# Extra result-free tensor-engine matmuls, full-height and half-height, between the first two slots' projections

A Trainium2 kernel in raw Bass, reviewed for correctness before it was run.

## The reference

~~~python
import numpy as np
import jax
import jax.numpy as jnp
def _softmax(x, axis=-1):
    return jax.nn.softmax(x, axis=axis)
def _gelu(x):
    return jax.nn.gelu(x, approximate=True)
def _silu(x):
    return jax.nn.silu(x)
def _sigmoid(x):
    return jax.nn.sigmoid(x)
def _layernorm(x, axis=-1, eps=1e-05):
    m = jnp.mean(x, axis=axis, keepdims=True)
    v = jnp.var(x, axis=axis, keepdims=True)
    return (x - m) / jnp.sqrt(v + eps)
def _scatter_add(tgt, idx, src, axis=0):
    return tgt.at[idx].add(src)
def _segment_sum(src, seg, n):
    return jax.ops.segment_sum(src, seg, n)
kernel_name = 'mk_hybrid_d1_jaxref_r8_bd0821'
def setup_inputs(seed: int=0):
    np.random.seed(seed)
    _w = jnp.asarray
    def _L0_attn_a_setup():
        import jax, jax.numpy as jnp
        import numpy as np
        N_HEADS = 32
        N_KV_HEADS = 8
        DIM = 512
        HEAD_DIM = DIM // N_HEADS
        N_REP = N_HEADS // N_KV_HEADS
        ROPE_THETA = 10000.0
        def _apply_rope(x):
            seq = x.shape[2]
            hd = x.shape[-1]
            inv_freq = 1.0 / ROPE_THETA ** (jnp.arange(0, hd, 2, dtype=jnp.float32) / hd)
            angles = jnp.arange(seq, dtype=jnp.float32)[:, None] * inv_freq[None, :]
            cos = jnp.cos(angles)[None, None]
            sin = jnp.sin(angles)[None, None]
            x1 = x[..., 0::2]
            x2 = x[..., 1::2]
            r1 = x1 * cos - x2 * sin
            r2 = x1 * sin + x2 * cos
            return jnp.stack([r1, r2], axis=-1).reshape(x.shape)
        key = jax.random.key(seed)
        k1, k2, k3 = jax.random.split(key, 3)
        bs, seq = (1, 256)
        x = jax.random.normal(k1, (bs, seq, DIM), dtype=jnp.float32)
        w_qkv = jax.random.normal(k2, (DIM, HEAD_DIM * (N_HEADS + 2 * N_KV_HEADS)), dtype=jnp.float32) * 0.02
        w_o = jax.random.normal(k3, (N_HEADS * HEAD_DIM, DIM), dtype=jnp.float32) * 0.02
        return {'x': x, 'w_qkv': w_qkv, 'w_o': w_o}
    _L0_attn_a_in = _L0_attn_a_setup()
    def _L0_attn_b_setup():
        import jax, jax.numpy as jnp
        import numpy as np
        DIM = 512
        N_HEADS = 32
        N_KV_HEADS = 8
        HEAD_DIM = DIM // N_HEADS
        N_REP = N_HEADS // N_KV_HEADS
        THETA = 10000.0
        B, S = (4, 128)
        def _rope_cos_sin(seq_len):
            freqs = 1.0 / THETA ** (jnp.arange(0, HEAD_DIM, 2, dtype=jnp.float32) / HEAD_DIM)
            t = jnp.arange(seq_len, dtype=jnp.float32)
            ang = jnp.outer(t, freqs)
            return (jnp.cos(ang), jnp.sin(ang))
        def _apply_rope(x, cos, sin):
            xr = x[..., 0::2]
            xi = x[..., 1::2]
            c = cos[None, :, None, :]
            s = sin[None, :, None, :]
            out_r = xr * c - xi * s
            out_i = xr * s + xi * c
            return jnp.stack([out_r, out_i], axis=-1).reshape(x.shape)
        key = jax.random.key(seed)
        ks = jax.random.split(key, 5)
        sc = 1.0 / np.sqrt(DIM).astype(np.float32)
        x = jax.random.normal(ks[0], (B, S, DIM), jnp.float32)
        wq = jax.random.normal(ks[1], (DIM, N_HEADS * HEAD_DIM), jnp.float32) * sc
        wk = jax.random.normal(ks[2], (DIM, N_KV_HEADS * HEAD_DIM), jnp.float32) * sc
        wv = jax.random.normal(ks[3], (DIM, N_KV_HEADS * HEAD_DIM), jnp.float32) * sc
        wo = jax.random.normal(ks[4], (N_HEADS * HEAD_DIM, DIM), jnp.float32) * sc
        return {'x': x, 'wq': wq, 'wk': wk, 'wv': wv, 'wo': wo}
    _L0_attn_b_in = _L0_attn_b_setup()
    def _L0_ffn_setup():
        import jax, jax.numpy as jnp
        import numpy as np
        B, S, D_IN, D_OUT = (2, 256, 512, 512)
        E, K, R = (8, 2, 16)
        SCALING = 32.0 / 16.0
        key = jax.random.key(seed)
        ks = jax.random.split(key, 6)
        x = jax.random.normal(ks[0], (B, S, D_IN), dtype=jnp.float32)
        gate_w = jax.random.normal(ks[1], (E, D_IN), dtype=jnp.float32) * 0.02
        base_w = jax.random.normal(ks[2], (D_OUT, D_IN), dtype=jnp.float32) * 0.02
        base_b = jax.random.normal(ks[3], (D_OUT,), dtype=jnp.float32) * 0.02
        lora_A = jax.random.normal(ks[4], (E, R, D_IN), dtype=jnp.float32) * 0.02
        lora_B = jax.random.normal(ks[5], (E, D_OUT, R), dtype=jnp.float32) * 0.02
        return {'x': x, 'gate_w': gate_w, 'base_w': base_w, 'base_b': base_b, 'lora_A': lora_A, 'lora_B': lora_B}
    _L0_ffn_in = _L0_ffn_setup()
    _d = {'L0_attn_a_x': _L0_attn_a_in['x'], 'L0_attn_a_w_qkv': _L0_attn_a_in['w_qkv'], 'L0_attn_a_w_o': _L0_attn_a_in['w_o'], 'L0_attn_b_wq': _L0_attn_b_in['wq'], 'L0_attn_b_wk': _L0_attn_b_in['wk'], 'L0_attn_b_wv': _L0_attn_b_in['wv'], 'L0_attn_b_wo': _L0_attn_b_in['wo'], 'L0_ffn_gate_w': _L0_ffn_in['gate_w'], 'L0_ffn_base_w': _L0_ffn_in['base_w'], 'L0_ffn_base_b': _L0_ffn_in['base_b'], 'L0_ffn_lora_A': _L0_ffn_in['lora_A'], 'L0_ffn_lora_B': _L0_ffn_in['lora_B']}
    _x0 = _d['L0_attn_a_x']
    _d['L0_attn_a_x'] = jax.random.normal(jax.random.fold_in(jax.random.key(seed), 1), (8, 256, 512), dtype=_x0.dtype)
    del _x0
    return _d
def reference(L0_attn_a_x, L0_attn_a_w_qkv, L0_attn_a_w_o, L0_attn_b_wq, L0_attn_b_wk, L0_attn_b_wv, L0_attn_b_wo, L0_ffn_gate_w, L0_ffn_base_w, L0_ffn_base_b, L0_ffn_lora_A, L0_ffn_lora_B):
    def _L0_attn_a_ref(x, w_qkv, w_o):
        import jax, jax.numpy as jnp
        import numpy as np
        N_HEADS = 32
        N_KV_HEADS = 8
        DIM = 512
        HEAD_DIM = DIM // N_HEADS
        N_REP = N_HEADS // N_KV_HEADS
        ROPE_THETA = 10000.0
        def _apply_rope(x):
            seq = x.shape[2]
            hd = x.shape[-1]
            inv_freq = 1.0 / ROPE_THETA ** (jnp.arange(0, hd, 2, dtype=jnp.float32) / hd)
            angles = jnp.arange(seq, dtype=jnp.float32)[:, None] * inv_freq[None, :]
            cos = jnp.cos(angles)[None, None]
            sin = jnp.sin(angles)[None, None]
            x1 = x[..., 0::2]
            x2 = x[..., 1::2]
            r1 = x1 * cos - x2 * sin
            r2 = x1 * sin + x2 * cos
            return jnp.stack([r1, r2], axis=-1).reshape(x.shape)
        bs, seq, _ = x.shape
        qkv = x @ w_qkv
        q_sz = N_HEADS * HEAD_DIM
        kv_sz = N_KV_HEADS * HEAD_DIM
        xq = qkv[..., :q_sz].reshape(bs, seq, N_HEADS, HEAD_DIM).transpose(0, 2, 1, 3)
        xk = qkv[..., q_sz:q_sz + kv_sz].reshape(bs, seq, N_KV_HEADS, HEAD_DIM).transpose(0, 2, 1, 3)
        xv = qkv[..., q_sz + kv_sz:].reshape(bs, seq, N_KV_HEADS, HEAD_DIM).transpose(0, 2, 1, 3)
        xq = _apply_rope(xq)
        xk = _apply_rope(xk)
        keys = jnp.repeat(xk, N_REP, axis=1)
        values = jnp.repeat(xv, N_REP, axis=1)
        scale = 1.0 / jnp.sqrt(jnp.float32(HEAD_DIM))
        scores = jnp.einsum('bhsd,bhtd->bhst', xq, keys) * scale
        causal = jnp.tril(jnp.ones((seq, seq), dtype=bool))[None, None]
        scores = jnp.where(causal, scores, -jnp.inf)
        probs = jax.nn.softmax(scores, axis=-1)
        out = jnp.einsum('bhst,bhtd->bhsd', probs, values)
        out = out.transpose(0, 2, 1, 3).reshape(bs, seq, N_HEADS * HEAD_DIM)
        return out @ w_o
    def _L0_attn_b_ref(x, wq, wk, wv, wo):
        import jax, jax.numpy as jnp
        import numpy as np
        DIM = 512
        N_HEADS = 32
        N_KV_HEADS = 8
        HEAD_DIM = DIM // N_HEADS
        N_REP = N_HEADS // N_KV_HEADS
        THETA = 10000.0
        B, S = (4, 128)
        def _rope_cos_sin(seq_len):
            freqs = 1.0 / THETA ** (jnp.arange(0, HEAD_DIM, 2, dtype=jnp.float32) / HEAD_DIM)
            t = jnp.arange(seq_len, dtype=jnp.float32)
            ang = jnp.outer(t, freqs)
            return (jnp.cos(ang), jnp.sin(ang))
        def _apply_rope(x, cos, sin):
            xr = x[..., 0::2]
            xi = x[..., 1::2]
            c = cos[None, :, None, :]
            s = sin[None, :, None, :]
            out_r = xr * c - xi * s
            out_i = xr * s + xi * c
            return jnp.stack([out_r, out_i], axis=-1).reshape(x.shape)
        bsz, seq_len, _ = x.shape
        q = (x @ wq).reshape(bsz, seq_len, N_HEADS, HEAD_DIM)
        k = (x @ wk).reshape(bsz, seq_len, N_KV_HEADS, HEAD_DIM)
        v = (x @ wv).reshape(bsz, seq_len, N_KV_HEADS, HEAD_DIM)
        cos, sin = _rope_cos_sin(seq_len)
        q = _apply_rope(q, cos, sin)
        k = _apply_rope(k, cos, sin)
        k = jnp.repeat(k, N_REP, axis=2)
        v = jnp.repeat(v, N_REP, axis=2)
        scores = jnp.einsum('bqhd,bkhd->bhqk', q, k) / np.float32(np.sqrt(HEAD_DIM))
        mask = jnp.triu(jnp.full((seq_len, seq_len), -jnp.inf, dtype=scores.dtype), k=1)
        scores = scores + mask
        attn = jax.nn.softmax(scores.astype(jnp.float32), axis=-1).astype(q.dtype)
        out = jnp.einsum('bhqk,bkhd->bqhd', attn, v).reshape(bsz, seq_len, N_HEADS * HEAD_DIM)
        return out @ wo
    def _L0_ffn_ref(x, gate_w, base_w, base_b, lora_A, lora_B):
        import jax, jax.numpy as jnp
        import numpy as np
        B, S, D_IN, D_OUT = (2, 256, 512, 512)
        E, K, R = (8, 2, 16)
        SCALING = 32.0 / 16.0
        gate_logits = jnp.einsum('bsd,ed->bse', x, gate_w)
        weights, selected = jax.lax.top_k(gate_logits, K)
        weights = jax.nn.softmax(weights.astype(jnp.float32), axis=2).astype(x.dtype)
        result = jnp.einsum('bsd,od->bso', x, base_w) + base_b
        w_full = jnp.sum(jax.nn.one_hot(selected, E, dtype=x.dtype) * weights[..., None], axis=2)
        low = jnp.einsum('bsd,erd->ebsr', x, lora_A)
        lora_out = jnp.einsum('ebsr,eor,bse->bso', low, lora_B, w_full)
        result = result + SCALING * lora_out
        return result
    x = L0_attn_a_x
    x = x + _L0_attn_a_ref(_layernorm(x, axis=-1), L0_attn_a_w_qkv, L0_attn_a_w_o)
    x = x + _L0_ffn_ref(_layernorm(x, axis=-1), L0_ffn_gate_w, L0_ffn_base_w, L0_ffn_base_b, L0_ffn_lora_A, L0_ffn_lora_B)
    x = x + _L0_attn_b_ref(_layernorm(x, axis=-1), L0_attn_b_wq, L0_attn_b_wk, L0_attn_b_wv, L0_attn_b_wo)
    x = x + _L0_ffn_ref(_layernorm(x, axis=-1), L0_ffn_gate_w, L0_ffn_base_w, L0_ffn_base_b, L0_ffn_lora_A, L0_ffn_lora_B)
    return x
_drawn_inputs = setup_inputs
def setup_inputs(seed=0):
    import zlib
    import numpy as np
    out = dict(_drawn_inputs(seed))
    spreads = {}
    factors = {}
    for name, (base, spread) in spreads.items():
        noise = np.random.default_rng([zlib.crc32(name.encode()), seed]).standard_normal(out[name].shape)
        drawn = base * np.exp(spread * noise) if base else spread * noise
        out[name] = jnp.asarray(drawn.astype(out[name].dtype))
    for name, factor in factors.items():
        out[name] = (out[name] * factor).astype(out[name].dtype)
    return out
~~~

## The kernel before

This version passed the check below.

Parts that the change does not touch are left out, as marked.

~~~python
from contextlib import ExitStack
import concourse.bass as bass
from concourse import mybir
F32 = mybir.dt.float32
F32R = mybir.dt.float32r
U32 = mybir.dt.uint32
ALU = mybir.AluOpType
ACT = mybir.ActivationFunctionType
AX = mybir.AxisListType
P = 128
D = 512
NT = 16
NB = 8
NL = 2
SLOTS = NL * NB
LAST = 2 * SLOTS - 1
RING = 15
XR = 5
EPS = 1e-5
LOWEST = -3e38
SEMS = """axn oxn fxn at ft ah fh al fl nba nbf nga ngf nea nef npa npf nca ncf q0 q1 q2 qe0 qe1 qe2 sw0 sw1 sw2 rc0 rc1 rc2 rs0 rs1
rs2 ra0 ra1 ra2 rh0 rh1 rh2 rl0 rl1 rl2 vt ve st0 st1 st2 st3 sa m mz ml mt mc md0 md1 b ex sel pq pv oe0 oe1 xc
# ... lines 23 to 32 left out
def hybrid_block_kernel(nc, x_in, wqa, woa, wqb, wob, wg, wb, wl, bias_in, trig_in, kmask_in, krow_in, iden_in,
                        mask_in, iota_in, sums, mid, out):
    with ExitStack() as ctx:
        def sb(name, shape, dt):
            return ctx.enter_context(nc.sbuf_tensor(name, shape, dt))
        def pb(name, shape):
            return ctx.enter_context(nc.psum_tensor(name, shape, F32))
        X = sb("X", [P, 2 * XR, D], F32)
        Wst = sb("Wst", [P, 1536], F32)
        WQh = sb("WQh", [P, 4, 768], F32R)
        WQl = sb("WQl", [P, 4, 768], F32R)
        WOh = sb("WOh", [P, 4, D], F32R)
        WOl = sb("WOl", [P, 4, D], F32R)
        WG = sb("WG", [P, 4, 272], F32R)
# ... lines 47 to 51 left out
        XH = sb("XH", [P, 4, D], F32R)
        XL = sb("XL", [P, 4, D], F32R)
        Qf = sb("Qf", [P, 6, 256], F32)
        Qs = sb("Qs", [P, 5, 256], F32)
        R = sb("R", [P, 9, 256], F32R)
        Rh = sb("Rh", [P, 4, 256], F32R)
        QK = sb("QK", [P, 4, 1536], F32R)
        V = sb("V", [P, 2, 2, 8, 32], F32)
        PT = sb("PT", [P, RING, 512], F32)
        EF = sb("EF", [P, 2, 2, 2, 128], F32)
        ND = sb("ND", [P, 2, 2, 2, 128], F32)
        Lc = sb("Lc", [P, 128], F32)
        OH = sb("OH", [P, 4, 2, 128], F32R)
        OL = sb("OL", [P, 4, 2, 128], F32R)
# ... lines 66 to 68 left out
        mv = sb("mv", [P, 2, 2, 2], F32)
        ve_ = sb("ve", [P, 2, 2], F32)
        rs = sb("rs", [P, 2, 2], F32)
        nme = sb("nme", [P, 2, 2], F32)
# ... lines 73 to 83 left out
        LH = sb("LH", [P, 256], F32R)
        LL = sb("LL", [P, 256], F32R)
# ... lines 86 to 96 left out
        SA = [pb(f"SA{i}", [P, 512]) for i in range(2)]
        SB = [pb(f"SB{i}", [P, 512]) for i in range(2)]
        T = [pb(f"T{i}", [P, 512]) for i in range(4)]
        S = {name: ctx.enter_context(nc.semaphore("s_" + name)) for name in SEMS.split()}
        def cols(dram, c, n):
            return dram[c * P:(c + 1) * P, 0:n]
        NL_ = Qs[:, 0:4, :].rearrange("p (o q) (j t) -> p o q j t", o=2, j=2)
        wch = [(cols(wqa, c, 768), WQh[:, c, :], WQl[:, c, :], 768) for c in range(4)]
        wch += [(cols(woa, c, D), WOh[:, c, :], WOl[:, c, :], D) for c in range(4)]
        wch += [(cols(wg, c, 136), WG[:, c, 0:136], WG[:, c, 136:272], 136) for c in range(4)]
        wch += [(cols(wb, c, D), WBh[:, c, :], WBl[:, c, :], D) for c in range(4)]
        wch += [(cols(wl, 0, D), WLh[:, :], WLl[:, :], D)]
        wch += [(cols(wqb, c, 768), WQh[:, c, :], WQl[:, c, :], 768) for c in range(4)]
        wch += [(cols(wob, c, D), WOh[:, c, :], WOl[:, c, :], D) for c in range(4)]
        PTf = PT[:, :, :].rearrange("p a b -> p (a b)")
# ... lines 112 to 269 left out
            e.dma_start(bias[:, :], bias_in).then_inc(S["c_bias"], 16)
            e.dma_start(iota[:, :], iota_in).then_inc(S["c_iota"], 16)
            st(4, 1); st(4, 0); st(4, 2)
            st(5, 1); st(5, 0); st(5, 2); xc(0); st(6, 0); st(6, 2); st(6, 1); rd(0); sw(2, 2)
            sw(2, 0); rr(0); st(7, 0); st(7, 1); st(7, 2); sw(2, 1); xc(1); rd(1); rr(1); st(8, 1); st(9, 1)
            st(8, 0); st(9, 0); st(8, 2); st(9, 2); xc(2); st(10, 0); st(10, 2); st(10, 1); sw(3, 2); rd(2)
            rr(2); st(11, 0); st(11, 1); st(11, 2); sw(3, 0); xc(3); rd(3); sw(3, 1); rr(3); st(12, 1); store(0)
            store(1); st(13, 1); st(12, 0); xl(5); st(13, 0); st(12, 2); st(13, 2); xc(4); st(14, 0); st(14, 2)
            st(14, 1); rd(4); sw(4, 2); rr(4); st(15, 0); st(15, 1); st(15, 2); sw(4, 0); xc(5); rd(5)
            st(16, 1); rr(5); sw(4, 1); store(2); store(3); st(17, 1); xl(6); st(16, 0); st(17, 0); st(16, 2)
            for s in range(4, 12):
                xc(2 * s - 2); st(4 * s + 1, 2); st(4 * s + 2, 0)
                if s == 9:
                    wd(24)
                rd(2 * s - 2)
                if s == 6:
                    wd(17)
                if s == 6:
                    wd(18)
                rr(2 * s - 2); st(4 * s + 2, 2); sw(s + 1, 2); st(4 * s + 2, 1); st(4 * s + 3, 0)
                st(4 * s + 3, 1); st(4 * s + 3, 2); sw(s + 1, 0); xc(2 * s - 1)
                if s == 6:
                    wd(19)
                rd(2 * s - 1)
                if s == 6:
                    wd(20)
                sw(s + 1, 1); rr(2 * s - 1); store(2 * s - 4)
                if s == 8:
                    wd(21)
                store(2 * s - 3)
                if s == 8:
                    wd(22)
                if s == 8:
                    wd(23)
                st(4 * s + 4, 1); st(4 * s + 5, 1); xl(s + 3); st(4 * s + 4, 0); st(4 * s + 4, 2)
                st(4 * s + 5, 0)
            st(49, 2); xc(22); st(50, 0); st(50, 2); st(50, 1); rd(22); sw(13, 2); rr(22); st(51, 0); st(51, 1)
            st(51, 2); sw(13, 0); xc(23); rd(23); rr(23); sw(13, 1); st(52, 1); store(20); store(21); st(53, 1)
            xl(15); st(52, 0); st(53, 0); st(52, 2); st(53, 2); xc(24); st(54, 0); st(54, 2); st(54, 1); rd(24)
            sw(14, 2); rr(24); st(55, 0); st(55, 1); st(55, 2); sw(14, 0); xc(25); rd(25); sw(14, 1); rr(25)
            st(56, 1); store(22); store(23); st(57, 1); st(56, 0); st(57, 0); st(56, 2); st(57, 2); xc(26)
            st(58, 0); st(58, 2); st(58, 1); rd(26); sw(15, 2); rr(26); st(59, 0); st(59, 1); st(59, 2)
            sw(15, 0); xc(27); rd(27); rr(27); sw(15, 1); st(60, 1); store(24); store(25); st(61, 1); st(60, 0)
            st(61, 0); st(60, 2); st(61, 2); xc(28); st(62, 0); st(62, 2); st(62, 1); rd(28); rr(28); st(63, 0)
            st(63, 1); st(63, 2); xc(29); rd(29); store(26); rr(29); store(27); xc(30); rd(30); rr(30); xq(31, 0); xq(31, 1)
            store(28); store(29); store(30); store(31)
            for i in range(4):
                w.wait_ge(S[f"out{i}"], 16 * (2 * NT // 4))
        @block.tensor
        def _(e):
            w = Waits(e)
            def front(c, n, t, free):
                w.wait_ge(S[c + "xn"], n + 1)
                w.wait_ge(S["c_id"], 16)
                if free[0]:
                    w.wait_ge(S[free[0]], free[1] + 1)
                for k in range(4):
                    ins = e.transpose(t[:, k * P:(k + 1) * P], xn[:, int(c == "f"), k * P:(k + 1) * P], iden[:, :])
                ins.then_inc(S[c + "t"], 1)
            def warm(n, c=256, t=SB[1]):
                w.wait_ge(S["vinit"], 1)
                for i in range(n):
                    e.matmul(t[:, 0:c], V[:, 0, 0, 0:4, :].rearrange("p g d -> p (g d)"),
                             V[:, :, :, :, :].rearrange("p s o g d -> p (s o g d)")[:, 0:c], start=True, stop=True,
                             skip_group_check=True)
            def qkv(s, b, k, t, free=("", 0)):
                weight(w, k if s < NB else 17 + k)
                w.wait_ge(S["al"], 2 * s + 2)
                if free[0]:
                    w.wait_ge(S[free[0]], free[1] + 1)
                for i in range(2):
                    o = t[:, i * 256:(i + 1) * 256]
                    r = slice(2, 4) if s == 1 else slice(0, 2)
                    xh, xl = XH[:, r, k * P:(k + 1) * P], XL[:, r, k * P:(k + 1) * P]
                    c = slice((2 * b + i) * P, (2 * b + i + 1) * P)
                    e.matmul(o, WQh[:, k, c], xh, start=(k == 0 and i == 0), stop=False, skip_group_check=True)
                    e.matmul(o, WQh[:, k, c], xl, start=False, stop=False, skip_group_check=True)
                    ins = e.matmul(o, WQl[:, k, c], xh, start=False, stop=(k == 3), skip_group_check=True)
                if k == 3:
                    ins.then_inc(S[f"q{b}"], 1)
            def vT(s, t, free):
                w.wait_ge(S["qe2"], s + 1)
                if free[0]:
                    w.wait_ge(S[free[0]], free[1] + 1)
                for q in range(2):
                    ins = e.transpose(t[:, q * P:(q + 1) * P], Qf[:, 5, q * P:(q + 1) * P], iden[:, :])
                ins.then_inc(S["vt"], 1)
            def A(p, i):
                s, gg = divmod(p, 4)
                k = 6 * p + i
                w.wait_ge(S[f"st{gg}"], 48 * (s + 1))
                w.wait_ge(S["m"], k - 1)
                t = SA[k % 2]
                if i >= 2:
                    e.matmul(t[:, :], queries(p, 96)[:, i - 2, 1, :], QK[0:96, gg, 1024:1536], start=True, stop=True,
                             skip_group_check=True).then_inc(S["sa"], 1)
                    return
                for j in range(2):
                    ins = e.matmul(t[:, j * 256:(j + 1) * 256].rearrange("p (a k) -> p a k", a=2),
                                   queries(p, 96)[:, 2 * i + j, 0, :], keys(p, 96)[:, :, 0, :], start=True, stop=True,
                                   skip_group_check=True)
                ins.then_inc(S["sa"], 1)
            def M2(p, t, free):
                w.wait_ge(S["m"], 6 * p + 6)
                w.wait_ge(S["mz"], 1)
                if free[0]:
                    w.wait_ge(S[free[0]], free[1] + 1)
                e.transpose(t[:, 0:128], nm[:, p % 2, :, :].rearrange("p r m -> p (r m)"), iden[:, :]).then_inc(S["mt"], 1)
            def B(u, i):
                p, k = u // 2, 3 * u + i
                w.wait_ge(S[f"md{p % 2}"], 32 * (p // 2 + 1))
                w.wait_ge(S["kr"], 4)
                w.wait_ge(S["ex"], k - 1)
                e.matmul(SB[k % 2][:, :].rearrange("p (j q) -> p j q", j=4), keys(p, 100)[:, u % 2, i // 2, :],
                         queries(p, 100)[:, :, min(i, 1), :], start=True, stop=True,
                         skip_group_check=True).then_inc(S["b"], 1)
            def PV(h, t0, free0, t1, free1):
                s, G = divmod(h, 2)
                w.wait_ge(S["ex"], 12 * h + 12)
                w.wait_ge(S["sel"], 8 * h + 8)
                w.wait_ge(S["ve"], s + 1)
                w.wait_ge(S["vinit"], 1)
                for free in (free0, free1):
                    if free[0]:
                        w.wait_ge(S[free[0]], free[1] + 1)
                for i in range(3):
                    for c in range(4):
                        u = 4 * h + c
                        ins = e.matmul((t0 if i == 0 else t1)[32 * c:32 * c + 32, :], V[:, s % 2, i // 2, 4 * G + c, :],
                                       PT[:, (3 * u + i) % RING, :], start=(i < 2), stop=(i != 1), skip_group_check=True)
                    if i == 0:
                        ins.then_inc(S["pq"], 1)
                ins.then_inc(S["pv"], 1)
            def oM(n, k, t, free=("", 0)):
                weight(w, 4 + k if n < NT else 21 + k)
                if n // 2 == SLOTS - 1 and k > 1:
                    w.wait_ge(S["nlo"], n % 2 + 1)
                else:
                    w.wait_ge(S["ol"], 2 * (n // 2) + 1 + k // 2)
                if free[0]:
                    w.wait_ge(S[free[0]], free[1] + 1)
                h, low = OH[:, k, n % 2, :], OL[:, k, n % 2, :]
                e.matmul(t[:, :], h, WOh[:, k, :], start=(k == 0), stop=False, skip_group_check=True)
                e.matmul(t[:, :], h, WOl[:, k, :], start=False, stop=False, skip_group_check=True)
                ins = e.matmul(t[:, :], low, WOh[:, k, :], start=False, stop=(k == 3), skip_group_check=True)
                if k == 3:
                    ins.then_inc(S["om"], 1)
            def fA(n, k, t, free=("", 0)):
                weight(w, 8 + k)
                w.wait_ge(S["fl"], n + 1)
                if free[0]:
                    w.wait_ge(S[free[0]], free[1] + 1)
                e.matmul(t[:, 0:272], XH[:, 2 + n % 2, k * P:(k + 1) * P], WG[:, k, :], start=(k == 0), stop=False,
                         skip_group_check=True)
                ins = e.matmul(t[:, 136:272], XL[:, 2 + n % 2, k * P:(k + 1) * P], WG[:, k, 0:136], start=False,
                               stop=(k == 3), skip_group_check=True)
                if k == 3:
                    ins.then_inc(S["fA"], 1)
            def fB(n, k, t, free=("", 0)):
                weight(w, 12 + k)
                w.wait_ge(S["fl"], n + 1)
                if free[0]:
                    w.wait_ge(S[free[0]], free[1] + 1)
                xh, xl = XH[:, 2 + n % 2, k * P:(k + 1) * P], XL[:, 2 + n % 2, k * P:(k + 1) * P]
                e.matmul(t[:, :], xh, WBh[:, k, :], start=(k == 0), stop=False, skip_group_check=True)
                e.matmul(t[:, :], xh, WBl[:, k, :], start=False, stop=False, skip_group_check=True)
                ins = e.matmul(t[:, :], xl, WBh[:, k, :], start=False, stop=False, skip_group_check=True)
                if k == 3:
                    ins.then_inc(S["fb"], 1)
            def fW(s, t, free):
                w.wait_ge(S["lw"], s + 1)
                if free[0]:
                    w.wait_ge(S[free[0]], free[1] + 1)
                for i in range(2):
                    ins = e.transpose(t[:, i * P:(i + 1) * P], glo[:, i, 0:128], iden[:, :])
                ins.then_inc(S["wt"], 1)
            def fC(n, t):
                weight(w, 16)
                w.wait_ge(S["ll"], n // 2 + 1)
                i = n % 2
                e.matmul(t[:, :], LH[:, i * P:(i + 1) * P], WLh[:, :], start=False, stop=False, skip_group_check=True)
                e.matmul(t[:, :], LH[:, i * P:(i + 1) * P], WLl[:, :], start=False, stop=False, skip_group_check=True)
                e.matmul(t[:, :], LL[:, i * P:(i + 1) * P], WLh[:, :], start=False, stop=True,
                         skip_group_check=True).then_inc(S["fC"], 1)
            warm(5); front("a", 0, T[2], ("", -1)); warm(1); front("a", 1, T[3], ("", -1)); warm(2)
            qkv(0, 2, 0, T[3], ("al", 1)); qkv(0, 2, 1, T[3]); qkv(0, 0, 0, T[0], ("", -1)); qkv(0, 2, 2, T[3])
            qkv(0, 2, 3, T[3]); qkv(0, 0, 1, T[0]); qkv(0, 0, 2, T[0]); vT(0, T[2], ("al", 0)); qkv(0, 0, 3, T[0])
            front("a", 2, T[3], ("qe2", 0)); qkv(0, 1, 0, T[1], ("", -1)); qkv(0, 1, 1, T[1]); qkv(0, 1, 2, T[1])
            qkv(0, 1, 3, T[1]); front("a", 3, T[2], ("ve", 0)); warm(2); qkv(1, 2, 0, T[3], ("al", 2))
            qkv(1, 2, 1, T[3]); qkv(1, 2, 2, T[3]); qkv(1, 2, 3, T[3]); qkv(1, 0, 0, T[0], ("qe0", 0))
            qkv(1, 0, 1, T[0]); qkv(1, 0, 2, T[0]); qkv(1, 0, 3, T[0]); qkv(1, 1, 0, T[1], ("qe1", 0))
            qkv(1, 1, 1, T[1]); warm(1); A(0, 0); A(0, 1); qkv(1, 1, 2, T[1]); A(0, 2); A(0, 3); qkv(1, 1, 3, T[1]); A(0, 4)
            warm(1); A(0, 5); warm(1); A(1, 0); M2(0, T[2], ("al", 3)); warm(1); A(1, 1); warm(1)
            A(1, 2); warm(1); A(1, 3); front("a", 4, T[2], ("ml", 0)); warm(1, 128); A(1, 4)
            warm(1); A(1, 5); warm(1); A(2, 0); M2(1, T[0], ("qe0", 1)); A(2, 1); warm(2); B(0, 0); B(0, 1)
            vT(1, T[2], ("al", 4)); front("a", 5, T[3], ("qe2", 1)); B(0, 2); A(2, 2)
            B(1, 0); A(2, 3); B(1, 1); A(2, 4); B(1, 2); A(2, 5); A(3, 0); M2(2, T[1], ("qe1", 1)); B(2, 0)
            B(2, 1); A(3, 1); B(2, 2); B(3, 0); A(3, 2); A(3, 3); B(3, 1); A(3, 4); B(3, 2)
            qkv(2, 0, 0, T[0], ("ml", 1)); B(4, 0); A(3, 5); B(4, 1); qkv(2, 0, 1, T[0]); qkv(2, 0, 2, T[0])
            B(4, 2); M2(3, T[3], ("al", 5)); B(5, 0); PV(0, T[1], ("ml", 2), T[2], ("ve", 1)); B(5, 1)
            qkv(2, 2, 0, T[3], ("ml", 3)); qkv(2, 2, 1, T[3]); A(4, 0); A(4, 1); qkv(2, 2, 2, T[3]); B(5, 2)
            qkv(2, 2, 3, T[3]); B(6, 0); A(4, 2); B(6, 1); A(4, 3); qkv(2, 0, 3, T[0]); B(6, 2)
            qkv(2, 1, 0, T[1], ("oe0", 0)); A(4, 4); A(4, 5); B(7, 0); B(7, 1); qkv(2, 1, 1, T[1]); A(5, 0)
            B(7, 2); M2(4, T[2], ("oe1", 0)); A(5, 1); qkv(2, 1, 2, T[1]); qkv(2, 1, 3, T[1]); A(5, 2); A(5, 3)
            PV(1, T[0], ("qe0", 2), T[2], ("ml", 4)); A(5, 4); A(5, 5); B(8, 0); A(6, 0); B(8, 1); A(6, 1)
            vT(2, T[2], ("oe1", 1)); B(8, 2); A(6, 2); M2(5, T[0], ("oe0", 1)); B(9, 0); A(6, 3)
            front("a", 6, T[2], ("ve", 2)); A(6, 4); B(9, 1); oM(1, 0, T[0], ("ml", 5)); B(9, 2); A(6, 5)
            A(7, 0); oM(1, 1, T[0]); B(10, 0); M2(6, T[1], ("qe1", 2)); A(7, 1); B(10, 1); B(10, 2)
            oM(0, 0, T[1], ("ml", 6)); B(11, 0); A(7, 2); oM(0, 1, T[1]); A(7, 3); B(11, 1); A(7, 4); B(11, 2)
            front("a", 7, T[3], ("qe2", 2)); A(7, 5); B(12, 0); B(12, 1); B(12, 2); oM(0, 2, T[1])
            oM(0, 3, T[1]); oM(1, 2, T[0]); M2(7, T[3], ("al", 7)); B(13, 0); oM(1, 3, T[0])
            PV(2, T[1], ("ox", 0), T[2], ("al", 6)); B(13, 1); qkv(3, 2, 0, T[3], ("ml", 7)); qkv(3, 2, 1, T[3])
            A(8, 0); A(8, 1); qkv(3, 0, 0, T[0], ("ox", 1)); B(13, 2); qkv(3, 2, 2, T[3]); qkv(3, 2, 3, T[3])
            B(14, 0); A(8, 2); B(14, 1); A(8, 3); front("f", 0, T[1], ("oe0", 2)); qkv(3, 0, 1, T[0]); B(14, 2)
            A(8, 4); qkv(3, 0, 2, T[0]); A(8, 5); B(15, 0); front("f", 1, T[3], ("qe2", 3)); A(9, 0); B(15, 1)
            fA(0, 0, T[1], ("fl", 0)); fA(0, 1, T[1]); M2(8, T[2], ("oe1", 2)); A(9, 1); B(15, 2)
            fA(0, 2, T[1]); fA(0, 3, T[1]); qkv(3, 0, 3, T[0]); A(9, 2); fB(0, 0, T[3], ("fl", 1)); A(9, 3)
            fA(1, 0, T[1], ("fg", 0)); fA(1, 1, T[1]); fA(1, 2, T[1]); fA(1, 3, T[1]); A(9, 4)
            PV(3, T[0], ("qe0", 3), T[2], ("ml", 8)); A(9, 5); B(16, 0); fB(0, 1, T[3]); A(10, 0); B(16, 1)
            qkv(3, 1, 0, T[1], ("fg", 1)); B(16, 2); qkv(3, 1, 1, T[1]); A(10, 1); M2(9, T[0], ("oe0", 3))
            vT(3, T[2], ("oe1", 3)); A(10, 2); B(17, 0); fB(0, 2, T[3]); B(17, 1); A(10, 3); qkv(3, 1, 2, T[1])
            A(10, 4); B(17, 2); qkv(3, 1, 3, T[1]); fW(0, T[2], ("ve", 3)); fB(0, 3, T[3])
            fB(1, 0, T[0], ("ml", 9)); A(10, 5); B(18, 0); fB(1, 1, T[0]); fC(0, T[3]); M2(10, T[1], ("qe1", 3))
            B(18, 1); B(18, 2); front("a", 8, T[2], ("ll", 0)); A(11, 0); A(11, 1); fB(1, 2, T[0]); B(19, 0)
            fB(1, 3, T[0]); fC(1, T[0]); B(19, 1); A(11, 2); oM(2, 0, T[1], ("ml", 10)); B(19, 2)
            oM(2, 1, T[1]); A(11, 3); A(11, 4); oM(3, 0, T[0], ("fx", 1)); B(20, 0)
            front("a", 9, T[3], ("fx", 0)); A(11, 5); B(20, 1); oM(2, 2, T[1]); oM(3, 1, T[0]); oM(2, 3, T[1])
            B(20, 2); oM(3, 2, T[0]); M2(11, T[3], ("al", 9)); B(21, 0); PV(4, T[1], ("ox", 2), T[2], ("al", 8))
            oM(3, 3, T[0]); B(21, 1); qkv(4, 2, 0, T[3], ("ml", 11)); qkv(4, 2, 1, T[3]); A(12, 0); B(21, 2)
            A(12, 1); qkv(4, 0, 0, T[0], ("ox", 3)); qkv(4, 2, 2, T[3]); qkv(4, 2, 3, T[3]); B(22, 0); A(12, 2)
            B(22, 1); A(12, 3); front("f", 2, T[1], ("oe0", 4)); qkv(4, 0, 1, T[0]); A(12, 4); B(22, 2)
            A(12, 5); qkv(4, 0, 2, T[0]); B(23, 0); front("f", 3, T[3], ("qe2", 4)); A(13, 0)
            M2(12, T[2], ("oe1", 4)); A(13, 1); B(23, 1); fA(2, 0, T[1], ("fl", 2)); fA(2, 1, T[1]); B(23, 2)
            fA(2, 2, T[1]); fA(2, 3, T[1]); qkv(4, 0, 3, T[0]); A(13, 2); fB(2, 0, T[3], ("fl", 3)); A(13, 3)
            fA(3, 0, T[1], ("fg", 2)); fA(3, 1, T[1]); fA(3, 2, T[1]); fA(3, 3, T[1]); A(13, 4); A(13, 5)
            PV(5, T[0], ("qe0", 4), T[2], ("ml", 12)); A(14, 0); B(24, 0); fB(2, 1, T[3]); B(24, 1)
            qkv(4, 1, 0, T[1], ("fg", 3)); B(24, 2); qkv(4, 1, 1, T[1]); A(14, 1); M2(13, T[0], ("oe0", 5))
            vT(4, T[2], ("oe1", 5)); A(14, 2); B(25, 0); fB(2, 2, T[3]); B(25, 1); A(14, 3); qkv(4, 1, 2, T[1])
            A(14, 4); B(25, 2); qkv(4, 1, 3, T[1]); fW(1, T[2], ("ve", 4)); fB(2, 3, T[3])
            fB(3, 0, T[0], ("ml", 13)); A(14, 5); B(26, 0); fB(3, 1, T[0]); fC(2, T[3])
            M2(14, T[1], ("qe1", 4)); B(26, 1); B(26, 2); front("a", 10, T[2], ("ll", 1)); A(15, 0); A(15, 1)
            fB(3, 2, T[0]); B(27, 0); fB(3, 3, T[0]); fC(3, T[0]); B(27, 1); A(15, 2)
            oM(4, 0, T[1], ("ml", 14)); B(27, 2); oM(4, 1, T[1]); A(15, 3); A(15, 4); oM(5, 0, T[0], ("fx", 3))
            B(28, 0); front("a", 11, T[3], ("fx", 2)); A(15, 5); B(28, 1); oM(4, 2, T[1]); oM(5, 1, T[0])
            oM(4, 3, T[1]); B(28, 2); oM(5, 2, T[0]); M2(15, T[3], ("al", 11)); B(29, 0)
            PV(6, T[1], ("ox", 4), T[2], ("al", 10)); oM(5, 3, T[0]); B(29, 1); qkv(5, 2, 0, T[3], ("ml", 15))
            qkv(5, 2, 1, T[3]); A(16, 0); B(29, 2); A(16, 1)
            for s in range(4, 12):
                qkv(s + 1, 0, 0, T[0], ("ox", 2 * s - 3)); qkv(s + 1, 2, 2, T[3]); qkv(s + 1, 2, 3, T[3])
                B(8 * s - 2, 0); A(4 * s, 2); B(8 * s - 2, 1); A(4 * s, 3)
                front("f", 2 * s - 4, T[1], ("oe0", 2 * s - 2)); qkv(s + 1, 0, 1, T[0]); A(4 * s, 4)
                B(8 * s - 2, 2); A(4 * s, 5); qkv(s + 1, 0, 2, T[0]); B(8 * s - 1, 0)
                front("f", 2 * s - 3, T[3], ("qe2", s + 1)); A(4 * s + 1, 0)
                M2(4 * s, T[2], ("oe1", 2 * s - 2)); A(4 * s + 1, 1); B(8 * s - 1, 1)
# ... lines 524 to 532 left out
                B(8 * s + 1, 1); A(4 * s + 2, 3); qkv(s + 1, 1, 2, T[1]); A(4 * s + 2, 4); B(8 * s + 1, 2)
                qkv(s + 1, 1, 3, T[1]); fW(s - 2, T[2], ("ve", s + 1)); fB(2 * s - 4, 3, T[3])
                fB(2 * s - 3, 0, T[0], ("ml", 4 * s + 1)); A(4 * s + 2, 5); B(8 * s + 2, 0); fC(2 * s - 4, T[3])
                fB(2 * s - 3, 1, T[0]); M2(4 * s + 2, T[1], ("qe1", s + 1)); B(8 * s + 2, 1); B(8 * s + 2, 2)
# ... lines 537 to 542 left out
                oM(2 * s - 2, 2, T[1]); oM(2 * s - 1, 1, T[0]); oM(2 * s - 2, 3, T[1]); B(8 * s + 4, 2)
                oM(2 * s - 1, 2, T[0]); M2(4 * s + 3, T[3], ("al", 2 * s + 5)); B(8 * s + 5, 0)
                PV(2 * s, T[1], ("ox", 2 * s - 2), T[2], ("al", 2 * s + 4)); oM(2 * s - 1, 3, T[0])
                B(8 * s + 5, 1); qkv(s + 2, 2, 0, T[3], ("ml", 4 * s + 3)); qkv(s + 2, 2, 1, T[3])
                A(4 * s + 4, 0); B(8 * s + 5, 2); A(4 * s + 4, 1)
# ... lines 548 to 556 left out
            B(97, 1); A(50, 3); qkv(13, 1, 2, T[3]); A(50, 4); B(97, 2); qkv(13, 1, 3, T[3])
            fW(10, T[0], ("ve", 13)); fB(20, 3, T[2]); fB(21, 0, T[1], ("ml", 49)); A(50, 5); B(98, 0)
            fB(21, 1, T[1]); fC(20, T[2]); B(98, 1); B(98, 2); M2(50, T[3], ("qe1", 13))
            front("a", 28, T[0], ("ll", 10)); A(51, 0); A(51, 1); fB(21, 2, T[1]); B(99, 0); fB(21, 3, T[1])
            fC(21, T[1]); B(99, 1); A(51, 2); oM(22, 0, T[2], ("fx", 20)); B(99, 2); oM(22, 1, T[2]); A(51, 3)
            A(51, 4); oM(23, 0, T[3], ("ml", 50)); B(100, 0); front("a", 29, T[0], ("al", 28)); A(51, 5)
            B(100, 1); oM(22, 2, T[2]); oM(23, 1, T[3]); oM(22, 3, T[2]); B(100, 2); oM(23, 2, T[3])
            M2(51, T[1], ("fx", 21)); B(101, 0); PV(24, T[0], ("al", 29), T[2], ("ox", 22)); oM(23, 3, T[3])
            B(101, 1); qkv(14, 2, 0, T[1], ("ml", 51)); qkv(14, 2, 1, T[1]); A(52, 0); B(101, 2); A(52, 1)
            qkv(14, 0, 0, T[0], ("oe0", 24)); qkv(14, 2, 2, T[1]); qkv(14, 2, 3, T[1]); B(102, 0); A(52, 2)
# ... lines 567 to 574 left out
            B(105, 0); fB(22, 2, T[2]); B(105, 1); A(54, 3); qkv(14, 1, 2, T[1]); A(54, 4); B(105, 2)
            qkv(14, 1, 3, T[1]); fW(11, T[3], ("ve", 14)); fB(22, 3, T[2]); fB(23, 0, T[0], ("ml", 53))
            A(54, 5); B(106, 0); fB(23, 1, T[0]); fC(22, T[2]); B(106, 1); B(106, 2); M2(54, T[1], ("qe1", 14))
            front("a", 30, T[3], ("ll", 11)); A(55, 0); A(55, 1); fB(23, 2, T[0]); B(107, 0); fB(23, 3, T[0])
            fC(23, T[0]); B(107, 1); A(55, 2); oM(24, 0, T[2], ("fx", 22)); B(107, 2); oM(24, 1, T[2]); A(55, 3)
            A(55, 4); oM(25, 0, T[1], ("ml", 54)); B(108, 0); front("a", 31, T[3], ("al", 30)); A(55, 5)
            B(108, 1); oM(24, 2, T[2]); oM(25, 1, T[1]); oM(24, 3, T[2]); B(108, 2); oM(25, 2, T[1])
            M2(55, T[0], ("fx", 23)); B(109, 0); PV(26, T[3], ("al", 31), T[2], ("ox", 24)); oM(25, 3, T[1])
            B(109, 1); qkv(15, 2, 0, T[0], ("ml", 55)); qkv(15, 2, 1, T[0]); A(56, 0); B(109, 2); A(56, 1)
            qkv(15, 0, 0, T[3], ("oe0", 26)); qkv(15, 2, 2, T[0]); qkv(15, 2, 3, T[0]); B(110, 0); A(56, 2)
# ... lines 585 to 592 left out
            B(113, 0); fB(24, 2, T[2]); B(113, 1); A(58, 3); qkv(15, 1, 2, T[0]); A(58, 4); B(113, 2)
            qkv(15, 1, 3, T[0]); fW(12, T[1], ("ve", 15)); fB(24, 3, T[2]); fB(25, 0, T[3], ("ml", 57))
            A(58, 5); B(114, 0); fB(25, 1, T[3]); fC(24, T[2]); B(114, 1); B(114, 2); M2(58, T[0], ("qe1", 15))
            A(59, 0); A(59, 1); fB(25, 2, T[3]); B(115, 0); fB(25, 3, T[3]); fC(25, T[3]); B(115, 1); A(59, 2)
# ... lines 597 to 612 left out
            M2(63, T[3], ("ml", 62)); B(125, 0); B(125, 1); PV(30, T[1], ("fx", 27), T[2], ("ox", 28)); oM(29, 3, T[0])
            warm(1, t=SA[0]); B(125, 2); warm(1, t=SA[0]); B(126, 0); warm(2, t=SA[0]); front("f", 28, T[3], ("ml", 63))
            B(126, 1); warm(1, t=SA[0]); B(126, 2); B(127, 0); warm(1, t=SA[0]); B(127, 1)
            B(127, 2); fA(28, 0, T[0], ("ox", 29)); fA(28, 1, T[0]); fA(28, 2, T[0]); fA(28, 3, T[0])
            PV(31, T[1], ("oe0", 30), T[3], ("fl", 28)); front("f", 29, T[0], ("fg", 28))
# ... lines 618 to 628 left out
        def _(e):
# ... lines 630 to 647 left out
            def qe(s, b, t):
# ... lines 649 to 653 left out
                copy(Qf[:, 2 * b:2 * b + 2, :].rearrange("p c t -> p (c t)"), t[:, :]).then_inc(S[f"qe{b}"], 1)
            def ve(s, t):
                w.wait_ge(S["vt"], s + 1)
                w.wait_ge(S["pv"], 2 * s - 2)
                w.wait_ge(S["vinit"], 1)
                copy(V[:, s % 2, :, :, 0:32:2],
                     t[:, 0:256].rearrange("p (q g d) -> p q g d", q=2, d=16)).then_inc(S["ve"], 1)
            def rh(s, b):
                w.wait_ge(S[f"ra{b}"], s + 1)
# ... lines 663 to 683 left out
            def ex(u, i):
# ... lines 685 to 690 left out
                else:
                    w.wait_ge(S["wlp"], k - 5)
                e.activation(PT[:, k % RING, :], SB[k % 2][:, :], ACT.Exp, scale=0.25).then_inc(S["ex"], 1)
            def oe(h, q, t):
                w.wait_ge(S["pv" if q else "pq"], h + 1)
# ... lines 696 to 756 left out
            norm("a", 0); wh(0); norm("a", 1); high("a", 0, T[2]); high("a", 1, T[3]); wh(1); wh(2); wh(3)
            qe(0, 2, T[3]); wh(4); norm("a", 2); ve(0, T[2]); qe(0, 0, T[0]); high("a", 2, T[3]); norm("a", 3)
            rh(0, 2); qe(0, 1, T[1]); high("a", 3, T[2]); wh(5); rh(0, 0); wh(6); wh(7); rh(0, 1); qe(1, 2, T[3]); wh(12)
            wh(13); wh(14); qe(1, 0, T[0]); wh(15); wh(16); norm("a", 4); krows(); qe(1, 1, T[1]); mc(0, T[2])
            mr(0); high("a", 4, T[2]); norm("a", 5); mc(1, T[0]); ex(0, 0); mr(1); ex(0, 1); ve(1, T[2]); ex(0, 2)
            rh(1, 2); ex(1, 0); wh(8); wh(9); wh(10); wh(11)
            ex(1, 1); ex(1, 2)
# ... lines 764 to 766 left out
            ex(6, 2); ex(7, 0); ex(7, 1); ex(7, 2); mc(4, T[2]); qe(2, 1, T[1]); mr(4); oh(0); oe(1, 1, T[2])
            ex(8, 0); oe(1, 0, T[0]); ex(8, 1); ve(2, T[2]); mc(5, T[0]); ex(8, 2); ex(9, 0); mr(5); rh(2, 2)
            ex(9, 1); ex(9, 2); rh(2, 0); ex(10, 0); mc(6, T[1]); ex(10, 1); high("a", 6, T[2]); mr(6)
            ex(10, 2); ex(11, 0); norm("a", 7); ex(11, 1); oh(1); ex(11, 2); high("a", 7, T[3]); ex(12, 0)
# ... lines 771 to 773 left out
            fe(0, T[1]); mr(8); qe(3, 0, T[0]); fe(1, T[1]); oh(2); gate_exp(0); oe(3, 1, T[2]); gw(0)
            ex(16, 0); oe(3, 0, T[0]); ex(16, 1); ex(16, 2); rh(3, 2); ve(3, T[2]); mc(9, T[0]); ex(17, 0)
            ex(17, 1); mr(9); ex(17, 2); qe(3, 1, T[1]); lora_high(0, T[2]); rh(3, 0); ex(18, 0); mc(10, T[1])
            ex(18, 1); ex(18, 2); mr(10); high("a", 8, T[2]); ex(19, 0); norm("a", 9); oh(3); ex(19, 1)
# ... lines 778 to 781 left out
            fe(3, T[1]); gate_exp(1); oe(5, 1, T[2]); gw(1); ex(24, 0); oe(5, 0, T[0]); ex(24, 1); ex(24, 2)
            rh(4, 2); ve(4, T[2]); mc(13, T[0]); ex(25, 0); rh(4, 0); mr(13); ex(25, 1); ex(25, 2)
            lora_high(1, T[2]); qe(4, 1, T[1]); ex(26, 0); mc(14, T[1]); ex(26, 1); ex(26, 2); mr(14)
            high("a", 10, T[2]); ex(27, 0); oh(5); ex(27, 1); norm("a", 11); ex(27, 2); ex(28, 0)
            high("a", 11, T[3]); ex(28, 1); rh(4, 1); ex(28, 2); mc(15, T[3]); mr(15); oe(6, 0, T[1])
            oe(6, 1, T[2]); ex(29, 0); ex(29, 1)
            for s in range(4, 12):
# ... lines 789 to 802 left out
                oe(2 * s - 1, 1, T[2]); ex(8 * s, 0); oe(2 * s - 1, 0, T[0]); ex(8 * s, 1); ex(8 * s, 2)
                ve(s + 1, T[2]); mc(4 * s + 1, T[0]); ex(8 * s + 1, 0); mr(4 * s + 1); rh(s + 1, 2)
                if s == 6:
                    wh(17)
# ... lines 807 to 822 left out
            fe(20, T[0]); mr(48); qe(13, 0, T[1]); oh(22); fe(21, T[3]); gate_exp(10); oe(23, 1, T[1]); gw(10)
            ex(96, 0); oe(23, 0, T[0]); ex(96, 1); ex(96, 2); rh(13, 2); ve(13, T[0]); mc(49, T[1]); ex(97, 0)
            rh(13, 0); mr(49); ex(97, 1); ex(97, 2); lora_high(10, T[0]); qe(13, 1, T[3]); ex(98, 0); ex(98, 1)
            mc(50, T[3]); ex(98, 2); high("a", 28, T[0]); mr(50); ex(99, 0); oh(23); ex(99, 1); norm("a", 29)
# ... lines 827 to 830 left out
            oh(24); fe(23, T[1]); gate_exp(11); oe(25, 1, T[0]); gw(11); ex(104, 0); oe(25, 0, T[3]); ex(104, 1)
            ex(104, 2); rh(14, 2); ve(14, T[3]); mc(53, T[0]); ex(105, 0); rh(14, 0); ex(105, 1); mr(53)
            ex(105, 2); lora_high(11, T[3]); qe(14, 1, T[1]); ex(106, 0); ex(106, 1); mc(54, T[1]); ex(106, 2)
            high("a", 30, T[3]); mr(54); ex(107, 0); norm("a", 31); ex(107, 1); oh(25); ex(107, 2); rh(14, 1)
# ... lines 835 to 838 left out
            gate_exp(12); oe(27, 1, T[3]); gw(12); ex(112, 0); oe(27, 0, T[1]); ex(112, 1); ex(112, 2)
            rh(15, 2); ve(15, T[1]); mc(57, T[3]); ex(113, 0); rh(15, 0); mr(57); ex(113, 1); ex(113, 2)
            lora_high(12, T[1]); qe(15, 1, T[0]); ex(114, 0); ex(114, 1); mc(58, T[0]); ex(114, 2); ex(115, 0)
            mr(58); oh(27); ex(115, 1); ex(115, 2); ex(116, 0); ex(116, 1); rh(15, 1); ex(116, 2); mc(59, T[0])
# ... lines 843 to 855 left out
        def _(e):
# ... lines 857 to 918 left out
            def lq(h, q):
                G = h % 2
# ... lines 921 to 1150 left out
_IN = ["x", "wqa", "woa", "wqb", "wob", "wg", "wb", "wl", "bias", "trig", "kmask", "krow", "iden", "mask", "iota"]
def kernel(L0_attn_a_x, L0_attn_a_w_qkv, L0_attn_a_w_o, L0_attn_b_wq, L0_attn_b_wk, L0_attn_b_wv,
# ... lines 1153 to 1192 left out
    args = [nc.dram_tensor("in_" + n, arrays[n].shape, mybir.dt.from_np(arrays[n].dtype),
                           kind="ExternalInput").ap() for n in _IN]
    out = nc.dram_tensor("out_0", (2048, 512), F32, kind="ExternalOutput").ap()
    sums = nc.dram_tensor("sums", (16, 1024), F32, kind="Internal").ap()
    mid = nc.dram_tensor("mid", (2048, 512), F32, kind="Internal").ap()
# ... lines 1198 to 1201 left out
~~~

## The change

The change fills a stretch of the tensor engine's queue, just before slot 1's first projection, with matmuls whose results nobody uses. `whole` runs a full 128-row float32r product into `SB[0]`. `halves` splits the contraction into partitions 0 to 63 and 64 to 127 and sends the two products to `SB[0]` and `SB[1]`, so that the two row groups of the array can work side by side. The operands are projection weights already on chip, and the destination banks are the score banks before their first real use, so the model's outputs should not change.

~~~diff
--- before.py
+++ after.py
@@ -331,8 +331,17 @@
                 for i in range(n):
                     e.matmul(t[:, 0:c], V[:, 0, 0, 0:4, :].rearrange("p g d -> p (g d)"),
                              V[:, :, :, :, :].rearrange("p s o g d -> p (s o g d)")[:, 0:c], start=True, stop=True,
                              skip_group_check=True)
+            def whole(n):
+                for i in range(n):
+                    e.matmul(SB[0][:, :], WQh[:, 0, 0:128], WQh[:, 1, 0:512], start=True, stop=True,
+                             skip_group_check=True)
+            def halves(n, c):
+                for i in range(n):
+                    for r in range(2):
+                        e.matmul(SB[r][:, 0:c], WQh[64 * r:64 * r + 64, 0, 0:128], WQh[64 * r:64 * r + 64, 1, 0:c],
+                                 start=True, stop=True, skip_group_check=True)
             def qkv(s, b, k, t, free=("", 0)):
                 weight(w, k if s < NB else 17 + k)
                 w.wait_ge(S["al"], 2 * s + 2)
                 if free[0]:
@@ -454,9 +463,11 @@
             warm(5); front("a", 0, T[2], ("", -1)); warm(1); front("a", 1, T[3], ("", -1)); warm(2)
             qkv(0, 2, 0, T[3], ("al", 1)); qkv(0, 2, 1, T[3]); qkv(0, 0, 0, T[0], ("", -1)); qkv(0, 2, 2, T[3])
             qkv(0, 2, 3, T[3]); qkv(0, 0, 1, T[0]); qkv(0, 0, 2, T[0]); vT(0, T[2], ("al", 0)); qkv(0, 0, 3, T[0])
             front("a", 2, T[3], ("qe2", 0)); qkv(0, 1, 0, T[1], ("", -1)); qkv(0, 1, 1, T[1]); qkv(0, 1, 2, T[1])
-            qkv(0, 1, 3, T[1]); front("a", 3, T[2], ("ve", 0)); warm(2); qkv(1, 2, 0, T[3], ("al", 2))
+            qkv(0, 1, 3, T[1]); front("a", 3, T[2], ("ve", 0)); warm(2)
+            whole(1); halves(3, 512); whole(1); halves(4, 256); whole(1); halves(1, 512); whole(1)
+            qkv(1, 2, 0, T[3], ("al", 2))
             qkv(1, 2, 1, T[3]); qkv(1, 2, 2, T[3]); qkv(1, 2, 3, T[3]); qkv(1, 0, 0, T[0], ("qe0", 0))
             qkv(1, 0, 1, T[0]); qkv(1, 0, 2, T[0]); qkv(1, 0, 3, T[0]); qkv(1, 1, 0, T[1], ("qe1", 0))
             qkv(1, 1, 1, T[1]); warm(1); A(0, 0); A(0, 1); qkv(1, 1, 2, T[1]); A(0, 2); A(0, 3); qkv(1, 1, 3, T[1]); A(0, 4)
             warm(1); A(0, 5); warm(1); A(1, 0); M2(0, T[2], ("al", 3)); warm(1); A(1, 1); warm(1)
~~~

## The check

The check is the build for the chip, then a run in the instruction-level simulator with its race detector on. The run must end, and the outputs must be finite and agree with the reference within bounds. The ways it can end:

A. it passes
B. a data race: two accesses to the same memory (SBUF, PSUM or DRAM) that nothing orders, a PSUM bank conflict among them
C. a semaphore race: a wait that different increments can meet, or an increment or clear that is not ordered with a wait and can change what the wait sees
D. deadlock or hang: instructions wait on each other for ever, whether the build finds the cycle, the simulator stops, or the run times out
E. NaN or inf turns up in an output or on the way
F. wrong values: finite, but they differ from the reference by more than the check allows
G. a read of memory that was never written or still holds another tile's data, or an access out of bounds
H. the build refuses the kernel: no space, an operand or instruction that the hardware rules do not allow, or a check of the builder such as low-precision accumulation
I. the chip stops the program with an error

## The review, before the run

The change adds 20 tensor-engine instructions: four from `whole` and 2 × (3 + 4 + 1) = 16 from `halves`. They carry no wait and no increment. Correctness therefore rests on what the engine has already waited for and on who else touches the operands and banks.

**Operand readiness.** The new code reads `WQh[:, 0, 0:128]` and `WQh[:, 1, 0:512]` without calling `weight`. Earlier in the same queue, `qkv(0, 2, 0, ...)`, `qkv(0, 2, 1, ...)` and the matching calls for b = 0 and 1 ran `weight(w, k if s < NB else 17 + k)` with k = 0 and 1. Those calls read columns 0 to 767 of both chunks, so every element now read was already covered. No read of unwritten memory remains.

**Operand overwrite.** Chunks 17 and 18 of `wch` reuse `WQh[:, 0, :]` and `WQh[:, 1, :]`. `wh(17)` is issued only in the s = 6 trip. The old code already needed it ordered after the slot-7 projections. The new reads come before slot 1's in the same queue, so any wait on a later projection covers them.

**Bank SB[0].** Its first real writer is `B(0, 0)` (k = 0) and its visible reader is `ex(0, 0)`, which reads `SB[k % 2]` after that. The dummy writes precede `B(0, 0)` on the same engine. `B(0, 0)` itself waits on no prior reader, since its `ex` threshold is -1, so the unchanged kernel treats the bank as free until then.

**Bank SB[1].** `warm` already writes it by default in this phase, before `B(0, 1)`. The new writes join that pattern.

**Two row groups at once.** This is the new behaviour. The Trainium skill's "PSUM — Partial Sum Buffer" says two tensor-engine writes from different row tiles of one tiling mode into one bank and quadrant at the same time collide. Here r = 0 always goes to `SB[0]` and r = 1 always to `SB[1]`. Each is declared `[P, 512]` F32, which is 2 KiB per partition, a full bank. The lower and upper tiles therefore never meet in a bank.

Repeated r = 0 writes share rows 0 to 63, and repeated r = 1 writes share rows 64 to 127. `whole`, `warm` and `B` (128, 128 and 100 rows) overlap both halves.

**Accumulation state.** Every new matmul has `start=True, stop=True`, and no accumulation group is open in either SB bank. The 256-column halves leave columns 256 to 511 alone, but each later `B` uses `start=True` and writes all 512 columns. Open groups live in the T banks, and at this point none spans the insertion: `qkv(0, 1, 3)` has closed and `qkv(1, 2, 0)` has not begun.

**Shapes and dtypes.** Stationary is [128, 128] or [64, 128]; moving is 512 or 256 columns. Operand start partitions match at 0 or 64, and a 64-row piece at 64 is a legal array position. Outputs start at partition 0. `A` already uses float32r moving operands of 512 columns.

**Semaphores and deadlock.** No count changes and no wait is added. The engine is only delayed, and every consumer is gated by semaphores.

**Numerics.** The products are finite sums of small weights and nothing reads them.

**Least trusted place.** It is `WQh[64 * r:64 * r + 64, 0, 0:128]` as a float32r stationary operand at partition 64. No shown matmul uses a row tile off zero; `PV` tiles only columns, and in plain F32. A builder rule against float32r with row tiling would refuse it, but none of the stated rules does so. The second doubt is a hidden early use of `SB[0]`, which the first `B`, with no wait on a prior reader, argues against.

A 84%, B 4%, C 1%, D 1%, E 1%, F 1%, G 1%, H 6%, I 1%.

Forecast: A

## The result

The version passed the check. It also gave the right result on a Trainium2 chip.

## Which parts matter

Each of these was run through the same check:

- the change without its part at lines 458 to 458 (from `qkv(0, 1, 3, T[1]); front("a", 3, T[2], ("ve", 0)); warm(2); qkv(1, 2,`) of the kernel before: passed the check

## Why

The change adds 20 matmuls to the tensor engine's queue: four from `whole` and 2 × (3 + 4 + 1) = 16 from `halves`. None has a wait or an increment, so nothing new can deadlock and no semaphore count moves. Safety has to come from what the engine has already waited for and from who else uses the operands and banks.

**The weights are ready.** The new code reads `WQh[:, 0, 0:128]` and `WQh[:, 1, 0:512]` with no `weight` call. Earlier in the same queue, `qkv(0, 2, 0, T[3], ("al", 1)); qkv(0, 2, 1, T[3])` ran `weight(w, k if s < NB else 17 + k)` for k = 0 and 1. The slot 0 projections with b = 0, 1 and 2 read all 768 columns of both chunks. Had the calls stood beside the opening `warm(5)`, nothing shown would have ordered them after the writes of `WQh`. That placement was not run.

**The weights are not yet replaced.** `wch` entries 17 and 18 write the same two chunks again, and `wh(17)` stands under `if s == 6:`. The new reads precede slot 1's projections in the queue. Any wait for a later projection therefore covers them. The wait inside `wh` is not printed, so this step is an inference that the clean race check supports.

**The target banks are idle.** The first score product, `B(0, 0)`, has k = 0 and writes `SB[0]`. `B(0, 1)` has k = 1 and writes `SB[1]`. Both come after the insertion in the same queue, and `ex` reads `SB[k % 2]` for the scores that `B` left there; its wait on `B` is among the lines left out. `warm` already wrote `SB[1]` in this phase before the change. Each `B` uses `start=True` over all 512 columns, so no dummy value survives under it. The same calls placed after `B(0, 0)` could have replaced scores that `ex(0, 0)` had yet to read. That placement was not run.

**No accumulation is disturbed.** A `start=True` matmul clears the written-bits of a whole bank in the quadrants it writes. The open groups of the projections live in the T banks, and the new outputs are only `SB[0]` and `SB[1]`. The T bank of a projection as target between that projection's products would have lost its partial sum. That was not run.

**The two row groups keep to different banks.** In `halves`, the index r selects both the rows, `64 * r:64 * r + 64`, and the bank, `SB[r]`. Each bank tensor is [P, 512] in fp32, which is exactly one 2 KiB bank. The lower and upper row tiles therefore never write one bank. The Trainium skill's "PSUM — Partial Sum Buffer" states that different row tiles of one tiling mode writing one bank and quadrant at the same time raise a collision. Writing `SB[0]` for both values of r would have invited that. This slip was not run either, and nothing shown says whether the simulator would catch it.

**The build accepts the operands.** The one doubt with no precedent in the printed code was a float32r stationary operand starting at partition 64. The pass settles that it is legal here.

The run with a part left out removes every call and leaves two unused helpers, so the instruction stream is the old one. Its pass says nothing about which of these orderings carried the result. Nothing shown tells whether the two halves overlapped in time, or whether the added work changed the kernel's speed.

## On a chip

A simulator pass alone would leave open how silicon runs half-height matmuls from two row groups side by side; the code keeps the two groups out of one bank by tying the row group to the bank through r. This version also gave the right result on a Trainium2 chip, but the dummy products are never read, so that result does not check their values.

## The review in hindsight

The forecast was right. Its main step on the new behaviour was to see the row group tied to the bank: "r = 0 always goes to `SB[0]` and r = 1 always to `SB[1]`". With it went the finding that slot 0's `qkv` calls had already waited for both weight chunks. Naming the float32r operand at partition 64 as the least trusted place was sound, since no printed matmul showed such a use, and the build has now closed it.

The remark that later waits cover the new reads before `wh(17)` rests on a wait that is not printed. The review reasoned from what the old kernel needed, which is fair but not a quoted line. No real flaw affects the outcome.

## What to carry to other kernels

When matmuls with no useful result are added to a queue, check where they stand: after a wait that covers every operand byte they read, and before the first real use of the bank they write or behind a wait that covers every read of the results it holds. Check also that whatever later overwrites those operands waits for work behind the added matmuls in the queue. Check that no accumulation group is open in the target bank, because a starting matmul clears the whole bank's written-bits in its quadrants. When the contraction is split over row groups, give each group its own PSUM bank.
